# A change to a kernel

A Trainium2 kernel in raw Bass. Each change is traced through the code before it is run; then its result is given, and at the end why.

## The inputs

From the reference program:

~~~python
kernel_name = 'mk_gnn_resnorm_d2_gnn_r32_81ebd7'
~~~

The reference program's inputs, by name, type and shape:

~~~text
x: float32 [3125, 256]
src: int32 [53125]
dst: int32 [53125]
edge_attr_64: float32 [53125, 64]
edge_weight: float32 [53125]
L0_gnn_W1: float32 [256, 256]
L0_gnn_b1: float32 [256]
L0_gnn_W2: float32 [256, 256]
L0_gnn_b2: float32 [256]
L1_gnn_eps: float32 []
L1_gnn_ee_w1: float32 [64, 256]
L1_gnn_ee_b1: float32 [256]
L1_gnn_ee_w2: float32 [256, 256]
L1_gnn_ee_b2: float32 [256]
L1_gnn_w1: float32 [256, 1024]
L1_gnn_b1: float32 [1024]
L1_gnn_g1: float32 [1024]
L1_gnn_be1: float32 [1024]
L1_gnn_w2: float32 [1024, 1024]
L1_gnn_b2: float32 [1024]
L1_gnn_g2: float32 [1024]
L1_gnn_be2: float32 [1024]
L1_gnn_w3: float32 [1024, 256]
L1_gnn_b3: float32 [256]
L1_gnn_bn_g: float32 [256]
L1_gnn_bn_b: float32 [256]
~~~

## The kernel

This version passes the check below. Parts that the changes do not touch are left out, as marked.

~~~python
from contextlib import ExitStack
import concourse.bass as bass
from concourse import mybir
F32 = mybir.dt.float32
F32R = mybir.dt.float32r
I32 = mybir.dt.int32
ALU = mybir.AluOpType
ACT = mybir.ActivationFunctionType
AX_X = mybir.AxisListType.X
N, E, D, ED, H = 3125, 53125, 256, 64, 1024
P = 128
BLOCKS = -(-N // P)
# ... lines 13 to 29 left out
KH = H // 128
# ... lines 31 to 113 left out
def gnn_program(nc, x, xT, src, dst, weight, attrT, w1T, w2T, bias01, bias02, eps_in, ee_w1, ee_b1row, ee_b1,
# ... lines 115 to 119 left out
    with ExitStack() as keep:
# ... lines 121 to 234 left out
            DD = 11
            DA = 5
            X_READ, TABLE_MADE, HB_MADE = 4, 10, 11
            N_CONST = 16 * 14
            def ending(b):
                return isinstance(b, int) and b >= BLOCKS - ENDING
            def dd_of(b):
                return (dd_end[b - (BLOCKS - ENDING)], 0) if ending(b) else (dd, DD * b)
            def da_of(b):
                return (da_end[b - (BLOCKS - ENDING)], 0) if ending(b) else (da, DA * b)
            def after(eng, counter, b, n):
                made, at = counter(b)
                if exists(b):
                    wait(eng, made, at + n)
            def edge_bank(b):
                return ps_e[b - (BLOCKS - 3)] if isinstance(b, int) and b >= BLOCKS - 2 else ps_w
            def tile_cols(n, j, m=1):
                return bass.ds(n * TILES + j, m)
            def one(k):
                return bass.ds(k, 1)
            def piece(ap, k, m):
                return ap[bass.ds(k * m, m), :].rearrange("(k p) n -> p k n", p=128)
            def rows(ap, b):
                return ap[bass.ds(b * P, P), :]
        with ExitStack() as cb:
            def s2(name, shape, dt):
                return sb(name, shape, dt, cb)
            def m2(name):
                return sem(name)
            def place(address):
                assert nc.sbuf_base <= address
                if nc.sbuf_base < address:
                    s2(f"unused{address}", [P, (address - nc.sbuf_base) // 4], F32)
                assert nc.sbuf_base == address
            assert nc.sbuf_base == weights_base
            w1_low = s2("w1_low", [128, KD, H], F32R)
            w2_low = s2("w2_low", [128, KH, H], F32R)
            w3_low = s2("w3_low", [128, KH, D], F32R)
            w1_high = s2("w1_high", [128, KD, H], F32R)
            a1 = s2("a1", [128, 2, KH, P], F32R)
            ident_r = s2("ident_r", [P, P], F32R)
            place(raw_base + 8 * 4 * D)
            bias = s2("bias", [P, 2 * H + D], F32)
            w3_high = s2("w3_high", [128, KH, D], F32R)
            a2 = s2("a2", [128, 2, KH, P], F32R)
            aF = [s2(f"aF{n}", [128, KH, P], F32) for n in range(2)]
            zn = s2("zn", [P, H], F32)
            hT = s2("hT", [128, 2, KD * P], F32R)
            counts = hT[:, 1, :]
            bng, bnb = s2("bng", [P, D], F32), s2("bnb", [P, D], F32)
            place(msg_base + 8 * 16 * D)
            w2_high = s2("w2_high", [128, KH, H], F32R)
            source_oh = w2_high[:, 3:5, :].rearrange("p a (j n) -> p (a j) n", n=2 * P)
            place(msg_base + 16 * 16 * D)
            assert nc.sbuf_base + LAST_TILES * 8 * D <= early_end
            grow = s2("grow", [P, TILES, 2 * D], F32R)
            zero2 = s2("zero2", [P, P], F32)
            zrow = s2("zrow", [P, D], F32)
            hbx = s2("hbx", [P, D], F32)
            x1f = s2("x1f", [P, D], F32)
            h = s2("h", [P, D], F32)
            t = s2("t", [P, D], F32)
            v = s2("v", [P, D], F32)
            g1, be1 = s2("g1", [128, KH], F32), s2("be1", [128, KH], F32)
            g2, be2 = s2("g2", [128, KH], F32), s2("be2", [128, KH], F32)
            idx2 = [s2(f"idx2_{c}", [P, m], I32) for c, (_, m) in enumerate(CHUNKS)]
            bs = [s2(f"bs{n}", [P, 2, 6], F32) for n in range(2)]
            mv = [s2(f"mv{n}", [P, 8], F32) for n in range(2)]
            fs = s2("fs", [P, 6], F32)
            fm = s2("fm", [P, 8], F32)
            assert nc.sbuf_base <= stores_base
            ps_s = psum("ps_s", [P, 512], cb)
            ps_z = [psum(f"ps_z{n}", [P, 2, 512], cb) for n in range(2)]
            ps_tr = psum("ps_tr", [128, 2, 512], cb)
            ps_y = psum("ps_y", [P, 512], cb)
            consts2 = m2("consts2")
            bias_in = [m2(f"bias_in{layer}") for layer in range(3)]
            w_high, w_copied, w_ready = m2("w_high"), m2("w_copied"), m2("w_ready")
            prep2 = m2("prep2")
            z_open = [[m2(f"z_open{n}_{half}") for half in range(2)] for n in range(2)]
            y_open = m2("y_open")
            banks_written = m2("banks_written")
            rebased = m2("rebased")
            split_high = [m2(f"split_high{n}") for n in range(2)]
            idx2_ready = [m2(f"idx2_ready{c}") for c in range(3)]
            got = [m2(f"got{j}") for j in range(TILES)]
            hb_in, x1_in, x1_last_in = m2("hb_in"), m2("x1_in"), m2("x1_last_in")
            oh2_ready = m2("oh2_ready")
            sum_done = m2("sum_done")
            h_half, h_ready = m2("h_half"), m2("h_ready")
            h_turned = m2("h_turned")
            hT_high, hT_ready = m2("hT_high"), m2("hT_ready")
            z_done = [m2(f"z_done{n}") for n in range(2)]
            ln = [m2(f"ln{n}") for n in range(2)]
            std = [m2(f"std{n}") for n in range(2)]
            zn_ready = [[m2(f"zn_ready{n}_{half}") for half in range(2)] for n in range(2)]
            turned2 = [m2(f"turned2_{n}") for n in range(2)]
            relu_out = [m2(f"relu_out{n}") for n in range(2)]
            a_ready = [m2(f"a_ready{n}") for n in range(2)]
            y_done = m2("y_done")
            fin = m2("fin")
            fstd = m2("fstd")
            out_stored = m2("out_stored")
            FIRST_Z, LATE_Z = 5, 6
            AHEAD_GROUPS = 3
            SPLIT_SUM = 3
            LATE = 1
            LATE_SUM = 6
            LAST_SUM = SUMS - 1
            LN = 5
            FIN = 11
            X1_READ = 7
            pieces = [(w1_raw[:, k, :], w1_high[:, k, :], w1_low[:, k, :]) for k in range(KD)]
            pieces += [(w2_raw[:, k, :], w2_high[:, k, :], w2_low[:, k, :]) for k in range(KH)]
            pieces += [tuple(w[:, k:k + KH // 2, :] for w in (w3_raw, w3_high, w3_low)) for k in (0, KH // 2)]
            N_SPLIT = len(pieces)
            HALVES = 2 * N_SPLIT
            LAYER_1, LAYER_2 = 2 * KD, 2 * (KD + KH)
            assert HALVES == LAYER_2 + 4
            def flat(part, half):
                if len(part.shape) == 3:
                    part = part.rearrange("p a b -> p (a b)")
                return part[:, half * 512:(half + 1) * 512]
            LAST = BLOCKS - 1
            def half_bank(m):
                if m < 2:
                    return ps_z[0][:, m, :]
                if m < 14:
                    return (ps_z[1][:, 0, :], ps_z[1][:, 1, :], ps_y[:, :], ps_tr[:, 1, :])[(m - 2) % 4]
                return (ps_y[:, :], ps_z[0][:, 0, :], ps_z[0][:, 1, :])[(m - 14) % 3]
            def half_bank_free(m):
                if m < 6:
                    return 0
                if m < 14:
                    return m - 3
                return (13, 0, 0)[m - 14] if m < 17 else m - 2
            def a_of(layer, p):
                if isinstance(p, int) and (layer, p) in ((0, LAST), (1, LAST - 1)):
                    return (a2, a1)[layer]
                return (a1, a2)[layer]
            def z_of(layer, p):
                return ps_z[0] if layer == 1 and isinstance(p, int) and p == LAST else ps_z[layer]
        block = keep.enter_context(nc.Block())
        @block.sync
        def _(sp):
            def load_attr(n, c):
                j, m = CHUNKS[c]
                sp.nop(nofuse=True)
                sp.dma_start(attr[0:ED, j * P:(j + m) * P],
                             attrT[:, bass.ds((n * TILES + j) * P, m * P)]).then_inc(attr_in[c], 16)
            sp.dma_start(src_all[:, :], src).then_inc(src_in, 16)
            sp.dma_start(dst_i[:, :, :].rearrange("p b j -> p (b j)"), dst).then_inc(edges_in, 16)
            sp.dma_start(w_sb[:, :], weight).then_inc(weight_in, 16)
            sp.dma_start(we1[0:ED, :], ee_w1).then_inc(we1_in, 16)
            sp.dma_start(we1[ED:ED + 1, :], ee_b1row).then_inc(we1_in, 16)
            load_attr(0, 0)
            sp.dma_start(ident[:, :], ident_in).then_inc(consts, 16)
            for row in (0, LOW):
                sp.dma_start(b0_raw[row:row + 1, 0, :], bias01).then_inc(consts, 16)
                sp.dma_start(b0_raw[row:row + 1, 1, :], bias02).then_inc(consts, 16)
            sp.dma_start(eb1[:, :], ee_b1).then_inc(consts, 16)
            sp.dma_start(eb2[:, :], ee_b2).then_inc(consts, 16)
            sp.dma_start(eps_raw[:, :], eps_in).then_inc(consts, 16)
            for k in range(KD):
                sp.dma_start(w1T_sb[:, k, :], w1T[k * 128:(k + 1) * 128, :]).then_inc(consts, 16)
                sp.dma_start(w2T_sb[:, k, :], w2T[k * 128:(k + 1) * 128, :]).then_inc(consts, 16)
# ... lines 401 to 716 left out
        def _(pe):
# ... lines 718 to 737 left out
            def near_step(path, b, c, bank):
# ... lines 739 to 745 left out
                elif c == 1:
                    pe.wait_ge(message, NP * b + 2)
                elif c == SUMS - 1:
# ... lines 749 to 759 left out
            def products(b, part):
# ... lines 761 to 770 left out
                elif part < 2 * KD:
# ... lines 772 to 777 left out
                else:
                    if k == 0 and edge_bank(b) is ps_w:
                        after(pe, dd_of, b - 1, HB_MADE)
                    elif k == 0:
# ... lines 782 to 856 left out
            def second_stage():
# ... lines 858 to 892 left out
                def first_step(path, c):
# ... lines 894 to 903 left out
                    elif c > 1:
# ... lines 905 to 918 left out
                def turn_h(path, b):
                    pe.wait_ge(h_ready, b + 1)
                    wait(pe, relu_out[0 if path.skewed else 1], 2 * b)
# ... lines 922 to 929 left out
                def layer1(b, n):
# ... lines 931 to 937 left out
                    mm.then_inc(z_done[0], 1)
                def layer2(b, n, first=0, end=KH):
# ... lines 940 to 947 left out
                    if end == KH:
                        mm.then_inc(z_done[1], 1)
                def layer2_with(b, n, w):
# ... lines 951 to 959 left out
                    else:
# ... lines 961 to 963 left out
                        mm.then_inc(z_done[1], 1)
# ... lines 965 to 973 left out
                def turn_z(path, layer, b, half, free=None):
                    if free:
                        pe.wait_ge(relu_out[free[0]], 2 * free[1] + half + 1)
                    elif layer == 0:
                        pe.wait_ge(hT_ready, b + 1)
                        wait(pe, relu_out[1], 2 * (b - 1) + half + 1)
                    else:
                        pe.wait_ge(relu_out[0], 2 * b + half + 1)
# ... lines 982 to 1063 left out
                def last_blocks(path):
# ... lines 1065 to 1083 left out
                    for quarter in range(4):
                        pe.wait_ge(a_ready[1], 2 * LAST + quarter + 1)
                        for k in range(2 * quarter, 2 * quarter + 2):
                            mm = three(ps_y[:, 0:D], [a2[:, a, k, :] for a in range(2)],
# ... lines 1088 to 1140 left out
        def _(act):
# ... lines 1142 to 1146 left out
            def weight_highs(first, end):
                for whole, high_part, _ in pieces[first:end]:
                    act.activation(high_part, whole, ACT.Copy).then_inc(w_high, 1)
            def highs(path, q, n, k):
                j0, m = PAIRS[k]
                wait(act, summed, path.slot_free(q, k))
                for j in range(j0, j0 + m):
                    act.wait_ge(gathered[j], 16 * (q + (2 if path is General else 1)))
                    act.activation(msg[:, j, 0, 0:D], raw[:, j, :], ACT.Copy,
# ... lines 1156 to 1160 left out
            def turned(b):
                act.wait_ge(s_turned, b + 1)
                wait(act, edge_dense, b)
                act.activation(sT[:, :], ps_t[:, 0:4 * P], ACT.Copy).then_inc(sT_ready, 1)
            def leak(b):
                act.wait_ge(dense, b + 1)
                after(act, dd_of, b - 1, 1)
                act.activation(ol[:, :], ps_d[:, 0:D], ACT.Copy, scale=SLOPE).then_inc(da_of(b)[0], 1)
# ... lines 1169 to 1177 left out
            def table_high(b, par):
                after(act, dd_of, b, 9)
                act.activation(table[par][:, 0, :], tb[:, :], ACT.Copy).then_inc(da_of(b)[0], 1)
# ... lines 1181 to 1195 left out
            def near_program(path):
# ... lines 1197 to 1222 left out
                act.activation(counts, ps_sum[1][:, 0:2 * P], ACT.Copy).then_inc(counts_copied, 1)
# ... lines 1224 to 1237 left out
            def second_stage():
# ... lines 1239 to 1243 left out
                def open_z(layer, b, n):
                    wait(act, zn_ready[layer][n], b)
                    at = layer * H + n * 512
                    act.activation(ps_z[layer][:, n, :], bias[:, at:at + 512], ACT.Copy)\
                       .then_inc(z_open[layer][n], 1)
                def open_y(b):
                    wait(act, fin, FIN * (b - 1) + 1)
                    act.activation(ps_y[:, 0:D], bias[:, 2 * H:2 * H + D], ACT.Copy).then_inc(y_open, 1)
                def h_high(b):
                    act.wait_ge(h_turned, b + 1)
                    wait(act, z_done[0], 2 * b)
                    act.activation(hT[:, 0, :], ps_tr[:, 0, 0:KD * P], ACT.Copy).then_inc(hT_high, 1)
                def deviation(layer, b):
                    act.wait_ge(ln[layer], LN * b + 3)
                    act.activation(mv[layer][:, 2:3], mv[layer][:, 1:2], ACT.Sqrt, bias=ln_eps[:, :])\
                       .then_inc(std[layer], 1)
                def normalize(layer, b, free=None):
                    act.wait_ge(ln[layer], LN * (b + 1))
                    if free:
                        act.wait_ge(turned2[free[0]], 2 * (free[1] + 1))
                    elif layer == 0:
                        wait(act, turned2[1], 2 * b)
                    else:
                        act.wait_ge(turned2[0], 2 * (b + 1))
                    act.activation(zn[:, 0:512], z_of(layer, b)[:, 0, :], ACT.Identity,
                                   bias=mv[layer][:, 4:5], scale=mv[layer][:, 3:4]).then_inc(zn_ready[layer][0], 1)
                def relu(layer, b, half):
                    gg, bb = ((g1, be1), (g2, be2))[layer]
                    if half == 0:
                        wait(act, a_ready[layer], 2 * b)
                    act.wait_ge(turned2[layer], 2 * b + half + 1)
                    for c in range(4):
                        k = 4 * half + c
                        ins = act.activation(aF[layer][:, k, :], ps_tr[:, half, c * P:(c + 1) * P], ACT.Relu,
                                             bias=bb[:, k:k + 1], scale=gg[:, k:k + 1])
                    ins.then_inc(relu_out[layer], 1)
                def finish_std(b, n):
                    act.wait_ge(fin, FIN * b + (3, 9)[n])
                    act.activation(fm[:, 2 + n:3 + n], fm[:, 1:2] if n == 0 else fm[:, 5:6], ACT.Sqrt,
                                   bias=ln_eps[:, :]).then_inc(fstd, 1)
                def iteration(i):
                    if exists(i - 2):
                        finish_std(i - 2, 0)
                    if exists(i - 1):
                        open_y(i - 1)
                    if exists(i):
                        h_high(i)
                    if exists(i - 2):
                        finish_std(i - 2, 1)
                    if exists(i - 1):
                        deviation(1, i - 1)
                        normalize(1, i - 1)
                        if exists(i):
                            open_z(1, i, 0)
                        relu(1, i - 1, 0)
                    if exists(i):
                        deviation(0, i)
                        normalize(0, i)
                    if exists(i - 1):
                        relu(1, i - 1, 1)
                    if exists(i):
                        relu(0, i, 0)
                        relu(0, i, 1)
                        if exists(i - 1):
                            open_z(1, i, 1)
                        if exists(i + 1):
                            open_z(0, i + 1, 0)
                            open_z(0, i + 1, 1)
                def late_iteration(i):
                    if i == 1:
                        act.wait_ge(bias_in[2], 16)
                    h_high(i)
                    deviation(1, i - 1)
                    normalize(1, i - 1)
                    open_z(1, i, 0)
                    relu(1, i - 1, 0)
                    deviation(0, i)
                    normalize(0, i)
                    relu(1, i - 1, 1)
                    open_y(i - 1)
                    if exists(i - 2):
                        finish_std(i - 2, 0)
                    relu(0, i, 0)
                    relu(0, i, 1)
                    open_z(1, i, 1)
                    open_z(0, i + 1, 0)
                    open_z(0, i + 1, 1)
                    if exists(i - 2):
                        finish_std(i - 2, 1)
                def last_relu():
                    def high_quarter(quarter):
                        ks = slice(2 * quarter, 2 * quarter + 2)
                        act.wait_ge(relu_out[1], 2 * LAST + quarter + 1)
                        act.activation(a2[:, 0, ks, :], aF[1][:, ks, :], ACT.Copy).then_inc(split_high[1], 1)
                    act.wait_ge(z_done[1], 2 * BLOCKS)
                    for k in range(KH):
                        if k % 4 == 0:
                            act.wait_ge(turned2[1], 2 * LAST + k // 4 + 1)
                        ins = act.activation(aF[1][:, k, :], ps_tr[:, k // 4, (k % 4) * P:(k % 4 + 1) * P], ACT.Relu,
# ... lines 1343 to 1352 stand in the diff
                    at = H + n * 512
                    act.activation(z_of(1, LAST)[:, n, :], bias[:, at:at + 512], ACT.Copy).then_inc(z_open[1][n], 1)
                def last_blocks():
                    h_high(LAST)
                    open_y(LAST - 1)
                    finish_std(LAST - 2, 0)
                    finish_std(LAST - 2, 1)
                    deviation(0, LAST)
                    normalize(0, LAST, (1, LAST - 2))
                    open_last(0)
                    relu(0, LAST, 0)
                    relu(0, LAST, 1)
                    open_last(1)
                    deviation(1, LAST - 1)
                    normalize(1, LAST - 1, (0, LAST))
                    relu(1, LAST - 1, 0)
                    relu(1, LAST - 1, 1)
                    deviation(1, LAST)
                    normalize(1, LAST, (1, LAST - 1))
                    open_y(LAST)
                    last_relu()
                    finish_std(LAST - 1, 1)
                    finish_std(LAST, 0)
                    finish_std(LAST, 1)
                def first_block():
                    act.wait_ge(bias_in[0], 16)
                    act.wait_ge(w_ready, 2)
                    open_z(0, 0, 0)
                    open_z(0, 0, 1)
                    weight_highs(6, 8)
                    h_high(0)
                    weight_highs(8, N_SPLIT)
                    act.wait_ge(w_ready, 12)
                    act.wait_ge(bias_in[1], 16)
                    open_z(1, 0, 0)
                    open_z(1, 0, 1)
                    act.wait_ge(consts2, 96)
                    deviation(0, 0)
                    normalize(0, 0)
                    relu(0, 0, 0)
                    relu(0, 0, 1)
                    act.wait_ge(w_ready, HALVES)
                    open_z(0, 1, 0)
                    open_z(0, 1, 1)
                def near_program(path):
                    first_block()
                    for i in range(1, LATE + 1):
                        late_iteration(i)
                    with act.Fori(LATE + 1, BLOCKS - 2) as i:
                        iteration(i)
                    iteration(LAST - 1)
                    last_blocks()
                def general_program():
                    enter()
                    def general_block(b):
                        for layer in range(2):
                            for n in range(2):
                                open_z(layer, b, n)
                        open_y(b)
                        h_high(b)
                        for layer in range(2):
                            deviation(layer, b)
                            normalize(layer, b)
                            relu(layer, b, 0)
                            relu(layer, b, 1)
                        finish_std(b, 0)
                        finish_std(b, 1)
                    general_block(0)
                    with act.Fori(1, BLOCKS) as b:
                        general_block(b)
                return near_program, general_program
            second_near, second_general = second_stage()
            def near_stages(path):
                near_program(path)
                second_near(path)
            def general_stages():
                general_program()
                act.wait_ge(w_in, 16 * (KD + KH + 2))
                act.wait_ge(dd, DD * BLOCKS)
                weight_highs(0, N_SPLIT)
# ... lines 1433 to 1435 left out
        def _(dve):
# ... lines 1437 to 1519 left out
            def tail(b, n, par, lag=1):
# ... lines 1521 to 1526 left out
                elif n == 2:
                    dve.wait_ge(act_made, act_at + 3)
                    ins = dve.tensor_scalar(st[:, 2:3], st[:, 1:2], NORM_EPS, None, ALU.max)
                elif n == 3:
                    dve.wait_ge(made, at + 2)
                    ins = dve.reciprocal(st[:, 3:4], st[:, 2:3])
                elif n == X_READ:
# ... lines 1534 to 1536 left out
                elif n == 5:
                    dve.wait_ge(made, at + 4)
                    ins = dve.bn_stats(bn6[:, :], y[:, :])
                elif n == 6:
# ... lines 1541 to 1543 left out
                elif n == 7:
                    dve.wait_ge(act_made, act_at + 4)
                    ins = dve.reciprocal(st[:, 6:7], st[:, 5:6])
                elif n == 8:
# ... lines 1548 to 1551 left out
                elif n == 9:
                    dve.wait_ge(made, at + 8)
                    ins = dve.tensor_tensor(tb[:, :], x1[par][:, :], eb2[:, :], ALU.add)
                elif n == TABLE_MADE:
# ... lines 1556 to 1672 left out
                    general_block(b)
            def second_stage():
                def enter():
                    dve.memset(zero2[:, :], 0.0).then_inc(prep2, 1)
                    dve.memset(zrow[:, :], 0.0).then_inc(prep2, 1)
                    dve.tensor_copy(ident_r[:, :], ident[:, :]).then_inc(prep2, 1)
                def weight_lows(first, end):
                    for n in range(first, end):
                        whole, high_part, low_part = pieces[n]
                        dve.wait_ge(w_high, n + 1)
                        dve.tensor_tensor(low_part, whole, high_part.bitcast(F32), ALU.subtract).then_inc(w_ready, 1)
                def weight_lows_from_copies(first, end):
                    for m in range(first, end):
                        whole, _, low_part = (flat(part, m % 2) for part in pieces[m // 2])
                        dve.wait_ge(w_copied, m + 1)
                        dve.tensor_tensor(low_part, whole, half_bank(m), ALU.subtract).then_inc(w_ready, 1)
                rel2 = rel[:, :, :].rearrange("p b j -> p (b j)")
                dst2 = dst_f[:, :, :].rearrange("p b j -> p (b j)")
                def near_oh(path, p, group):
                    steps = [c for c in range(OH_GROUPS[group][0], OH_GROUPS[group][1] + 1) if c in sum_steps_at(p)]
                    if not steps:
                        return
                    wait(dve, sum_done, SUMS * (p - 1) + steps[-1] + 1)
                    span, j0, _ = path.steps[steps[0]]
                    m = sum(path.steps[c][2] for c in steps)
                    equal(dve, oh[:, path.slot[steps[0]]:path.slot[steps[0]] + m, :],
                          lane[:, (1 - span) * P:(2 - span) * P], rel2[:, tile_cols(block_at(p) + span, j0, m)], m)\
                        .then_inc(oh2_ready, sum(sum_inc_at(p, c) for c in steps))
                def take_h(b, steps, loaded):
                    dve.wait_ge(sum_done, steps)
                    wait(dve, hb_in, 16 * loaded)
                    wait(dve, h_turned, b)
                    if isinstance(loaded, int) and loaded == 0:
                        dve.tensor_tensor(h[:, :], ps_s[:, 0:D], hb[LAST % 2][:, :], ALU.add).then_inc(h_ready, 1)
                        return
                    dve.tensor_tensor(h[:, :], ps_s[:, 0:D], hbx[:, :], ALU.add).then_inc(h_half, 1)
                    dve.wait_ge(h_half, loaded)
                    dve.tensor_tensor(h[:, :], ps_s[:, D:2 * D], h[:, :], ALU.add).then_inc(h_ready, 1)
                def h_low(b):
                    dve.wait_ge(hT_high, b + 1)
                    dve.tensor_tensor(hT[:, 1, :], ps_tr[:, 0, 0:KD * P], hT[:, 0, :].bitcast(F32), ALU.subtract)\
                       .then_inc(hT_ready, 1)
                def stats(layer, b, n):
                    dve.wait_ge(z_done[layer], 2 * b + n + 1)
                    dve.bn_stats(bs[layer][:, n, :], z_of(layer, b)[:, n, :]).then_inc(ln[layer], 1)
                def aggregate(out_, in_, s, value):
                    dve.wait_ge(s, value)
                    dve.nop(nofuse=True)
                    dve.bn_aggr(out_, in_).then_inc(s, 1)
                def norm_scalars(layer, b):
                    m = mv[layer]
                    dve.wait_ge(std[layer], b + 1)
                    dve.reciprocal(m[:, 3:4], m[:, 2:3]).then_inc(ln[layer], 1)
                    dve.wait_ge(ln[layer], LN * b + 4)
                    dve.scalar_tensor_tensor(m[:, 4:5], m[:, 0:1], -1.0, m[:, 3:4], ALU.mult, ALU.mult)\
                       .then_inc(ln[layer], 1)
                def normalize(layer, b, free=None):
                    if free:
                        dve.wait_ge(turned2[free[0]], 2 * (free[1] + 1))
                    elif layer == 0:
                        wait(dve, turned2[1], 2 * b)
                    else:
                        dve.wait_ge(turned2[0], 2 * (b + 1))
                    m = mv[layer]
                    dve.tensor_scalar(zn[:, 512:H], z_of(layer, b)[:, 1, :], m[:, 0:1], m[:, 3:4], ALU.subtract,
                                      ALU.mult).then_inc(zn_ready[layer][1], 1)
                def split(layer, b, half):
                    a = a_of(layer, b)
                    if a is not (a1, a2)[layer]:
                        if layer == 0:
                            dve.wait_ge(y_done, LAST - 1)
                        else:
                            dve.wait_ge(z_done[1], 2 * LAST)
                    elif layer == 0:
                        wait(dve, z_done[1], 2 * b)
                    else:
                        wait(dve, y_done, b)
                    ks = slice(4 * half, 4 * half + 4)
                    dve.wait_ge(relu_out[layer], 2 * b + half + 1)
                    dve.tensor_copy(a[:, 0, ks, :], aF[layer][:, ks, :]).then_inc(split_high[layer], 1)
# ... lines 1753 to 1760 stand in the diff
                def step(b, n, ins):
                    ins.then_inc(fin, 1)
                    dve.wait_ge(fin, FIN * b + n)
                def x1_of(b):
                    return hbx if isinstance(b, int) and b == LAST else x1f
                def finish1(b):
                    dve.wait_ge(y_done, b + 1)
                    if x1_of(b) is hbx:
                        dve.wait_ge(x1_last_in, 16)
                    else:
                        dve.wait_ge(x1_in, 16 * (b + 1))
                    step(b, 1, dve.tensor_tensor(t[:, :], ps_y[:, 0:D], x1_of(b)[:, :], ALU.add))
                    step(b, 2, dve.bn_stats(fs[:, :], t[:, :]))
                    aggregate(fm[:, 0:2], fs[:, :], fin, FIN * b + 2)
                    dve.wait_ge(fin, FIN * b + 3)
                    dve.scalar_tensor_tensor(t[:, :], t[:, :], fm[:, 0:1], bng[:, :], ALU.subtract, ALU.mult)\
                       .then_inc(fin, 1)
                def finish2(b, first=5, end=10):
                    if first == 5:
                        dve.wait_ge(fstd, 2 * b + 1)
                        step(b, 5, dve.reciprocal(fm[:, 6:7], fm[:, 2:3]))
                        step(b, 6, dve.scalar_tensor_tensor(v[:, :], t[:, :], fm[:, 6:7], bnb[:, :], ALU.mult,
                                                            ALU.add))
                    if end == 10:
                        step(b, 7, dve.scalar_tensor_tensor(v[:, :], v[:, :], 0.0, x1_of(b)[:, :], ALU.max, ALU.add))
                        step(b, 8, dve.bn_stats(fs[:, :], v[:, :]))
                        aggregate(fm[:, 4:6], fs[:, :], fin, FIN * b + 8)
                def finish3(b):
                    dve.wait_ge(fstd, 2 * b + 2)
                    step(b, 10, dve.reciprocal(fm[:, 7:8], fm[:, 3:4]))
                    wait(dve, out_stored, 16 * b)
                    dve.tensor_scalar(res[:, :], v[:, :], fm[:, 4:5], fm[:, 7:8], ALU.subtract, ALU.mult)\
                       .then_inc(fin, 1)
                def iteration(path, i):
                    if exists(i - 2):
                        finish1(i - 2)
                    if exists(i + 1) and exists(i):
                        for group in range(AHEAD_GROUPS, len(OH_GROUPS)):
                            near_oh(path, i + 1, group)
                    if exists(i):
                        h_low(i)
                    if exists(i - 2):
                        finish2(i - 2)
                    if exists(i - 1):
                        stats(1, i - 1, 0)
                    if exists(i - 2):
                        finish3(i - 2)
                    if exists(i - 1):
                        stats(1, i - 1, 1)
                        aggregate(mv[1][:, 0:2], bs[1][:, :, :], ln[1], LN * (i - 1) + 2)
                        norm_scalars(1, i - 1)
                        normalize(1, i - 1)
                    if exists(i):
                        stats(0, i, 0)
                        stats(0, i, 1)
                        aggregate(mv[0][:, 0:2], bs[0][:, :, :], ln[0], LN * i + 2)
                        norm_scalars(0, i)
                        normalize(0, i)
                    split(1, i - 1, 0)
                    if exists(i + 2):
                        near_oh(path, i + 2, 0)
                    split(1, i - 1, 1)
                    split(0, i, 0)
                    if exists(i + 2):
                        near_oh(path, i + 2, 1)
                    split(0, i, 1)
                    if exists(i + 2):
                        near_oh(path, i + 2, 2)
                    if exists(i + 1):
                        take_h(i + 1, SUMS * (i + 2), i + 1)
                def late_iteration(path, i):
                    for group in range(3):
                        near_oh(path, i + 1, group)
                    h_low(i)
                    near_oh(path, i + 1, 3)
                    stats(1, i - 1, 0)
                    stats(1, i - 1, 1)
                    scalars(1, i - 1)
                    normalize(1, i - 1)
                    if exists(i - 2):
                        finish1(i - 2)
                    stats(0, i, 0)
                    stats(0, i, 1)
                    scalars(0, i)
                    normalize(0, i)
                    for group in range(4, len(OH_GROUPS)):
                        near_oh(path, i + 1, group)
                    split(1, i - 1, 0)
                    split(1, i - 1, 1)
                    split(0, i, 0)
                    split(0, i, 1)
                    if exists(i - 2):
                        finish2(i - 2)
                        finish3(i - 2)
                    take_h(i + 1, SUMS * (i + 2), i + 1)
                    for group in range(AHEAD_GROUPS):
                        near_oh(path, i + 2, group)
                def scalars(layer, b):
                    aggregate(mv[layer][:, 0:2], bs[layer][:, :, :], ln[layer], LN * b + 2)
                    norm_scalars(layer, b)
                def last_blocks():
                    finish1(LAST - 2)
                    h_low(LAST)
                    finish2(LAST - 2)
                    stats(1, LAST - 1, 0)
                    finish3(LAST - 2)
                    stats(0, LAST, 0)
                    stats(0, LAST, 1)
                    scalars(0, LAST)
                    normalize(0, LAST, (1, LAST - 2))
                    split(0, LAST, 0)
                    stats(1, LAST - 1, 1)
                    aggregate(mv[1][:, 0:2], bs[1][:, :, :], ln[1], LN * (LAST - 1) + 2)
                    split(0, LAST, 1)
                    norm_scalars(1, LAST - 1)
                    normalize(1, LAST - 1, (0, LAST))
                    stats(1, LAST, 0)
                    split(1, LAST - 1, 0)
                    split(1, LAST - 1, 1)
                    stats(1, LAST, 1)
# ... lines 1881 to 1892 stand in the diff
                    finish3(LAST)
                def first_block(path):
                    weight_lows_from_copies(0, 8)
                    take_h(0, SUMS, 0)
                    weight_lows_from_copies(8, 10)
                    h_low(0)
                    weight_lows_from_copies(10, 13)
                    stats(0, 0, 0)
                    weight_lows_from_copies(13, 14)
                    stats(0, 0, 1)
                    scalars(0, 0)
                    normalize(0, 0)
                    near_oh(path, 1, 0)
                    near_oh(path, 1, 1)
                    weight_lows_from_copies(14, 15)
                    split(0, 0, 0)
                    split(0, 0, 1)
                    weight_lows_from_copies(15, LAYER_2)
                    for group in range(2, len(OH_GROUPS)):
                        near_oh(path, 1, group)
                    weight_lows_from_copies(LAYER_2, HALVES)
                    dve.wait_ge(consts2, 96)
                    take_h(1, 2 * SUMS, 1)
                def near_program(path):
                    first_block(path)
                    for i in range(1, LATE + 1):
                        late_iteration(path, i)
                    with dve.Fori(LATE + 1, BLOCKS - 2) as i:
                        iteration(path, i)
                    iteration(path, LAST - 1)
                    last_blocks()
                def general_program():
                    enter()
                    weight_lows(0, N_SPLIT)
                    dve.wait_ge(consts2, 96)
                    dve.tensor_scalar(dst_f[:, :, :], dst_f[:, :, :], float(ROWS_PADDED), None, ALU.add).then_inc(rebased, 1)
                    dve.wait_ge(rebased, 1)
                    def general_block(b):
                        with dve.Fori(0, BLOCKS) as n:
                            q = b * BLOCKS + n
                            for k, (j0, m) in enumerate(PAIRS):
                                dve.wait_ge(sum_done, NP * q + k + 1)
                                equal(dve, oh[:, j0:j0 + m, :], lane[:, P:2 * P], dst2[:, tile_cols(n, j0, m)], m)\
                                    .then_inc(oh2_ready, 1)
                        dve.wait_ge(oh2_ready, NP * BLOCKS * (b + 1))
                        dve.tensor_scalar(dst_f[:, :, :], dst_f[:, :, :], float(-P), None, ALU.add)\
                           .then_inc(rebased, 1)
                        dve.wait_ge(rebased, b + 2)
                        take_h(b, NP * BLOCKS * (b + 1) + NP, b + 1)
                        h_low(b)
                        for layer in range(2):
                            stats(layer, b, 0)
                            stats(layer, b, 1)
                            aggregate(mv[layer][:, 0:2], bs[layer][:, :, :], ln[layer], LN * b + 2)
                            norm_scalars(layer, b)
                            normalize(layer, b)
                            split(layer, b, 0)
                            split(layer, b, 1)
                        finish1(b)
                        finish2(b)
                        finish3(b)
                    general_block(0)
                    with dve.Fori(1, BLOCKS) as b:
                        general_block(b)
                return near_program, general_program
            second_near, second_general = second_stage()
            def near_stages(path):
                near_program(path)
                second_near(path)
            def general_stages():
                general_program()
                second_general()
            choose(dve, lvl, near_stages, general_stages)
def build_arrays(inputs):
    import numpy as np
    a = {k: np.asarray(v) for k, v in inputs.items()}
    def col(v, fill):
        padded = np.full(EDGES_PADDED, fill, v.dtype)
        padded[:E] = v
        return np.ascontiguousarray(padded.reshape(BLOCKS * TILES, P).T)
# ... lines 1973 to 2007 left out
~~~

## The check

Each version is built for the chip and then run in the instruction-level simulator with its race detector on. The run must end, and the outputs must be finite and agree with the reference within bounds. A version can fail by a data race, a semaphore race, a deadlock, NaN or inf, wrong values, a read of memory that it has not written, or a refusal by the build. The simulator fills memory that was never written with NaN and refuses most reads of bytes that still belong to an earlier tile.

## Change 1, to the kernel above

~~~diff
--- before.py
+++ after.py
@@ -1343,10 +1343,9 @@
                                              bias=be2[:, k:k + 1], scale=g2[:, k:k + 1])
                         if k % 2 == 1:
                             ins.then_inc(relu_out[1], 1)
-                        elif k > 0:
-                            high_quarter(k // 2 - 1)
-                        if k == 4:
+                        if k == 5:
                             finish_std(LAST - 1, 0)
+                            high_quarter(2)
                     high_quarter(3)
                 def open_last(n):
                     act.wait_ge(zn_ready[0][n], BLOCKS)
@@ -1753,8 +1752,12 @@
                     dve.wait_ge(split_high[layer], 2 * b + half + 1)
                     dve.tensor_tensor(a[:, 1, ks, :], aF[layer][:, ks, :], a[:, 0, ks, :].bitcast(F32), ALU.subtract)\
                        .then_inc(a_ready[layer], 1)
-                def last_low(quarter):
+                def last_split(quarter):
                     ks = slice(2 * quarter, 2 * quarter + 2)
+                    if quarter < 2:
+                        dve.wait_ge(z_done[1], 2 * BLOCKS)
+                        dve.wait_ge(relu_out[1], 2 * LAST + quarter + 1)
+                        dve.tensor_copy(a2[:, 0, ks, :], aF[1][:, ks, :]).then_inc(split_high[1], 1)
                     dve.wait_ge(split_high[1], 2 * LAST + quarter + 1)
                     dve.tensor_tensor(a2[:, 1, ks, :], aF[1][:, ks, :], a2[:, 0, ks, :].bitcast(F32), ALU.subtract)\
                        .then_inc(a_ready[1], 1)
@@ -1881,12 +1884,12 @@
                     scalars(1, LAST)
                     normalize(1, LAST, (1, LAST - 1))
                     finish1(LAST - 1)
-                    last_low(0)
-                    last_low(1)
+                    last_split(0)
+                    last_split(1)
                     finish2(LAST - 1, 5, 7)
-                    last_low(2)
+                    last_split(2)
                     finish2(LAST - 1, 7, 10)
-                    last_low(3)
+                    last_split(3)
                     finish3(LAST - 1)
                     finish1(LAST)
                     finish2(LAST)
~~~

### Trace

1. The hunks, in order.
 - Hunk 1 (`last_relu` on ACT): the calls `high_quarter(k // 2 - 1)` at k = 2, 4, 6 go. `finish_std(LAST - 1, 0)` moves from after k = 4 to after k = 5, followed by `high_quarter(2)`; `high_quarter(3)` stays at the end. Touches `a2[:, 0]`, `aF[1]`, `split_high[1]`, `fstd`, `fin`, `relu_out[1]`.
 - Hunk 2 (`last_low` becomes `last_split` on DVE): for quarters 0 and 1, two waits and a `tensor_copy` into `a2[:, 0, ks, :]` that increments `split_high[1]`. Touches `z_done[1]`, `relu_out[1]`, `a2`, `aF[1]`.
 - Hunk 3 (`last_blocks` on DVE): four calls renamed.

2. The ACT loop by hand. At k = 0 comes `act.wait_ge(turned2[1], 2 * LAST + 1)`, then a Relu. At k = 1 the Relu increments `relu_out[1]` to 2·LAST+1. At k = 3 it becomes 2·LAST+2. At k = 4 there is the second `turned2` wait, to 2·LAST+2, and a Relu. At k = 5 the increment gives 2·LAST+3, then `finish_std(LAST - 1, 0)`, then `high_quarter(2)`, which waits for `relu_out[1]` ≥ 2·LAST+3 and copies k 4:6. At k = 6 a Relu only, at k = 7 the increment to 2·LAST+4, then `high_quarter(3)`. Quarters 2 and 3 are written by ACT, 0 and 1 by DVE, so each quarter of `a2[:, 0]` has exactly one writer.

3. Are the names and operands sound? `last_low` has four call sites printed, all renamed. The copy is `dve.tensor_copy(a2[:, 0, ks, :], aF[1][:, ks, :])`, with ks a range of two k values: F32 in SBUF to F32R in SBUF, shape [128, 2, 128] on both sides. The existing `split` issues the same instruction over four k values with the same tensors' types, so the operand form is legal. No buffer is added, so space does not change.

4. Can the new copy overwrite `a2` while PE still reads it? By `a_of`, (0, LAST) maps to `a2`, so layer 2 of block LAST reads it. `layer2` increments `z_done[1]` once per half, with `mm.then_inc(z_done[1], 1)`, making 2·BLOCKS when the last half is done. The new line `dve.wait_ge(z_done[1], 2 * BLOCKS)` stands before the copy. Matmuls complete in program order, so that wait covers the old readers.

5. Does the copy read finished `aF[1]`? Quarter 0 needs k = 0, 1 and waits `relu_out[1]` ≥ 2·LAST+1, reached by the k = 1 increment. Quarter 1 needs k = 2, 3 and waits for 2·LAST+2, the k = 3 increment. Only ACT increments `relu_out[1]` in the printed lines, so each value names one Relu. Those bytes are written first.

6. Could the moved `finish_std` close a cycle? It waits `fin` ≥ FIN·(LAST−1)+3, whose increment is the `bn_aggr` in `finish1(LAST - 1)`. DVE issues `finish1(LAST - 1)` before `last_split(0)`, and it waits on `y_done` and `x1_in`, not on anything that ACT makes after k = 5. ACT then proceeds. `finish2(LAST - 1, 5, 7)` waits for `fstd`, which ACT gives at k = 5 with no dependence on DVE's split. No cycle is visible here.

7. Now the counts of `split_high[1]`. Before block LAST, every increment comes from DVE's `split(1, b, half)`, two per block, ending at 2·LAST after `split(1, LAST - 1, 1)`. Formerly all four further increments were ACT's, in quarter order, so 2·LAST+q+1 named quarter q. Now the four are D0 and D1 from DVE and A2 and A3 from ACT. The wait in `last_split` is unchanged: `dve.wait_ge(split_high[1], 2 * LAST + quarter + 1)`. Which increment meets 2·LAST+1?

8. Is A2 held back until D0 is done? `high_quarter(2)` has one wait of its own, `relu_out[1]` ≥ 2·LAST+3, produced by ACT itself. The instruction before it, the Sqrt, waits for `fin` ≥ FIN·(LAST−1)+3, from `finish1` on DVE. After that `bn_aggr`, DVE still has the `scalar_tensor_tensor` of `finish1` to issue, then the waits and the copy D0. So nothing in A2's past depends on D0, D1 or their reads. Conversely D0 waits for `relu_out[1]` ≥ 2·LAST+1 and `z_done[1]`, neither of which follows A2. The two increments are unordered.

9. A concrete schedule: DVE passes `finish1`; ACT has finished k = 5, issues the Sqrt as soon as `fin` rises, and runs A2, making `split_high[1]` = 2·LAST+1. DVE has issued D0, still in its pipeline. The wait for 2·LAST+1 then passes on A2's increment. The subtraction reads `a2[:, 0, 0:2, :]`, which D0 has just been writing. The Trainium skill, on the Vector engine, says that the drain after an instruction does not make a same-engine read after a write safe, so this semaphore was the only ordering for that pair, and it does not hold. On another schedule D0 lands first and the value is correct; the wait can therefore be met by different increments.

10. Quarter 1 has the same form: 2·LAST+2 can be D0 plus A2 while D1 is in flight. For quarter 2, 2·LAST+3 can be reached by D0, D1 and A2, but also by D0, A2 and A3 with D1 not yet landed, so the ambiguity runs on. Quarter 3 needs all four increments and is exact.

11. Does PE suffer otherwise? It waits `a_ready[1]` ≥ 2·LAST+quarter+1, incremented only by DVE's subtractions in order. With the waits above unsound, the high part of quarters 0 and 1 has no certain completion edge into PE beyond that chain either. This is a consequence of the same fault.

12. Weighing. Legality, space, WAR on `a2`, reads of `aF[1]` and the absence of deadlock closed on printed lines. What stays open is `split_high[1]`, incremented by two engines without order, with DVE waits for intermediate values. The unsoundness does not depend on timing, since no edge orders A2 against D0 or its wait. The forecast is a semaphore race at `last_split(0)`; the data race between the copy and the subtraction of `a2[:, 0]` is the secondary form, and wrong values are less likely to be met first.

Verdict before the run: it fails with a semaphore race (chance of passing: 4 in 100).

### Result

The version failed with a semaphore race.

~~~text
SemaphoreRace: Activation (I-19943) increments semaphore 184:split_high1 from 50 to 51 and is not ordered after DVE (I-26041)'s wait for it >= 49, which can be met by DVE (I-26039) (incremented it to 49) and also by this update: on hardware the wait may pass after either.
~~~

## Trying a fix

Steps 7 to 9 found it: 184:split_high1, DVE's wait (I-26041) for 49, DVE's increment to 49 (I-26039), Activation's 50 to 51 (I-19943). The repair must count DVE's copies apart from Activation's; `split_high[0]` permits this without holding Activation back; a wait would.

~~~diff
--- before.py
+++ after.py
@@ -1758,6 +1758,8 @@
                         dve.wait_ge(z_done[1], 2 * BLOCKS)
                         dve.wait_ge(relu_out[1], 2 * LAST + quarter + 1)
-                        dve.tensor_copy(a2[:, 0, ks, :], aF[1][:, ks, :]).then_inc(split_high[1], 1)
-                    dve.wait_ge(split_high[1], 2 * LAST + quarter + 1)
+                        dve.tensor_copy(a2[:, 0, ks, :], aF[1][:, ks, :]).then_inc(split_high[0], 1)
+                        dve.wait_ge(split_high[0], 2 * BLOCKS + quarter + 1)
+                    else:
+                        dve.wait_ge(split_high[1], 2 * LAST + quarter - 1)
                     dve.tensor_tensor(a2[:, 1, ks, :], aF[1][:, ks, :], a2[:, 0, ks, :].bitcast(F32), ALU.subtract)\
                        .then_inc(a_ready[1], 1)
~~~

`split_high[0]` stands at 50 after `split(0, LAST, 1)`; only DVE raises it, to 51 and 52 for quarters 0 and 1. `split_high[1]` stands at 48, and only Activation then raises it, to 49 and 50 for quarters 2 and 3. Each wait has one set of increments. The new risk is a left-out user of `split_high[0]`, which is unlikely, since every printed user is DVE's `split`; no semaphore or space is added. Chance of passing: 91 in 100.

The patched version passed the check.

The pass confirms that separate counts end the race and that the run ends with correct values; the patched version was not run on a chip. The patch cures the fault and keeps the change's division of the copies, two on DVE and two on ACT, with no wait added to ACT. A wait in `high_quarter(2)` for both DVE copies would also order the counts, so the try's "must" was too strict, but it would make ACT wait for DVE. The try's "unlikely" about `split_high[0]` was a guess at left-out lines, and the pass shows no harm from it.

## Why change 1 failed

A wait for an intermediate count is sound when every increment it does not count is ordered after the wait, or after the increments it counts. The message states the failure of both: the wait may pass after either update.

In the kernel before the change, ACT alone raised the count for the four quarters, in queue order, so each value named one quarter.

On hardware the result can be wrong: if ACT comes first, the subtraction may read its own high part while the copy is in flight. That order was not run.

The trace in hindsight. The forecast was right, and steps 7 and 8 decided it.

Step 10 goes too far at quarter 2. Its subtraction needs A2, and A3 follows A2 on ACT's queue, so any three of the four increments include A2. Nor is D1 likely to be outstanding there: `finish2(LAST - 1, 5, 7)` makes DVE wait for later DVE instructions on a strict FIFO queue, and the trace left these waits out. No run shows the case alone. Step 11's doubt about the high part is likely too wide for the same reason: each subtraction follows its copy on DVE's queue, so its increment of `a_ready[1]` likely comes after the copy has landed, and the low part is what the fault puts at risk.

Step 6 leaned on left-out PE lines for `y_done`. The patched version keeps that order of ACT and DVE calls and ended, which settles the deadlock doubt in the simulator. The data race of step 12 rested on the same wait, and the patched version shows none.

To carry over. When part of a job moves to a second engine that raises the same semaphore, with increments of 1 as here, check each wait on an intermediate count: every increment that it does not count must be ordered after the wait or after the increments that it counts. Where that does not hold, a separate semaphore for each engine is one cure, and a wait that makes the order is another.
